# A change to a kernel

A Trainium2 kernel in Tile for eight cores. Each change is traced through the code before it is run; then its result is given, and at the end why.

## The inputs

From the reference program:

~~~python
kernel_name = 'mk_prb_d1_jaxref_r4_9857e3'
_drawn_inputs = setup_float32
def setup_float32(seed: int=0):
    np.random.seed(seed)
    _w = jnp.asarray
    def _L0_attn_setup():
        import jax, jax.numpy as jnp
        import numpy as np
        import math
        DIM, NHEAD, WINDOW = (256, 16, 128)
        DK = DIM // NHEAD
        key = jax.random.key(0)
        k1, k2, k3 = jax.random.split(key, 3)
        x = jax.random.normal(k1, (4, 512, DIM), dtype=jnp.float32)
        w_qkv = jax.random.normal(k2, (3 * DIM, DIM), dtype=jnp.float32) * (1.0 / math.sqrt(DIM))
        w_proj = jax.random.normal(k3, (DIM, DIM), dtype=jnp.float32) * (1.0 / math.sqrt(DIM))
        return {'x': x, 'w_qkv': w_qkv, 'w_proj': w_proj}
    _L0_attn_in = _L0_attn_setup()
    def _L0_ffn_setup():
        import jax, jax.numpy as jnp
        import numpy as np
        B, S, H, I, E, K = (2, 128, 256, 128, 64, 8)
        key = jax.random.key(0)
        ks = jax.random.split(key, 8)
        return {'hidden_states': jax.random.normal(ks[0], (B, S, H), dtype=jnp.float32), 'router_w': jax.random.normal(ks[1], (H, E), dtype=jnp.float32) * 0.02, 'shared_gate_w': jax.random.normal(ks[2], (H, I), dtype=jnp.float32) * 0.02, 'shared_up_w': jax.random.normal(ks[3], (H, I), dtype=jnp.float32) * 0.02, 'shared_down_w': jax.random.normal(ks[4], (I, H), dtype=jnp.float32) * 0.02, 'expert_gate_k': jax.random.normal(ks[5], (E, H, I), dtype=jnp.float32) * 0.02, 'expert_up_k': jax.random.normal(ks[6], (E, H, I), dtype=jnp.float32) * 0.02, 'expert_down_k': jax.random.normal(ks[7], (E, I, H), dtype=jnp.float32) * 0.02}
    _L0_ffn_in = _L0_ffn_setup()
    _d = {'L0_attn_x': _L0_attn_in['x'], 'L0_attn_w_qkv': _L0_attn_in['w_qkv'], 'L0_attn_w_proj': _L0_attn_in['w_proj'], 'L0_ffn_router_w': _L0_ffn_in['router_w'], 'L0_ffn_shared_gate_w': _L0_ffn_in['shared_gate_w'], 'L0_ffn_shared_up_w': _L0_ffn_in['shared_up_w'], 'L0_ffn_shared_down_w': _L0_ffn_in['shared_down_w'], 'L0_ffn_expert_gate_k': _L0_ffn_in['expert_gate_k'], 'L0_ffn_expert_up_k': _L0_ffn_in['expert_up_k'], 'L0_ffn_expert_down_k': _L0_ffn_in['expert_down_k']}
    _x0 = _d['L0_attn_x']
    _d['L0_attn_x'] = jax.random.normal(jax.random.fold_in(jax.random.key(0), 1), (4, 1024, 256), dtype=_x0.dtype)
    del _x0
    return _d
def setup_float32(seed=0):
    import zlib
    import numpy as np
    out = dict(_drawn_inputs(seed))
    spreads = {}
    factors = {'L0_ffn_router_w': 8.0,
     'L0_ffn_shared_gate_w': 4.846,
     'L0_ffn_shared_up_w': 4.784,
     'L0_ffn_shared_down_w': 4.809,
     'L0_ffn_expert_gate_k': 8.0,
     'L0_ffn_expert_up_k': 8.0,
     'L0_ffn_expert_down_k': 8.0}
    for name, (base, spread) in spreads.items():
        noise = np.random.default_rng([zlib.crc32(name.encode()), seed]).standard_normal(out[name].shape)
        drawn = base * np.exp(spread * noise) if base else spread * noise
        out[name] = jnp.asarray(drawn.astype(out[name].dtype))
    for name, factor in factors.items():
        out[name] = (out[name] * factor).astype(out[name].dtype)
    return out
def setup_inputs():
    return {k: jnp.asarray(v).astype(jnp.bfloat16) for k, v in setup_float32(0).items()}
~~~

## The kernel

This version passes the check below.

~~~python
import ml_dtypes
import numpy as np
import concourse.bass as bass
from concourse import mybir
from concourse.libnrt import (
    PhysicalAddress,
    get_dma_mask_from_physical,
    logical_to_physical_core_id,
)
from concourse.kernels.custom_comms.operand import DstId, remote_transfer
BF = mybir.dt.bfloat16
F32 = mybir.dt.float32
ALU = mybir.AluOpType
ACT = mybir.ActivationFunctionType
AX = mybir.AxisListType
POOL = mybir.EngineType.Pool
SP = mybir.EngineType.SP
NB = 4
NKB = 5
E = 64
SL = 32
G = 16
SUM_MIN, SUM_MAX = 1e-25, 1e30
RING = 10
PROGRAM = """
    H 0 0; norm 2 V; norm 3 A; norm 4 A; D 0 0 0 A; D 0 0 1 A; H 1 0; xa 0 V; xa 1 V; D 1 0 0 V; D 1 0 1 A; q 0 A V; k 0 A;
    gate 0; exps 0; sl 0; up 0; top8 1; S 0 0; v 0 2 V; H 0 1; v 2 2 V; S 0 1; v 4 1 V; H 1 1; D 0 1 0 V; D 0 1 1 A; wts 0;
    S 0 2; D 1 1 0 A; D 1 1 1 A; acc 0; W 0 0; gate 1; q 1 A V; sl 1; W 1 0; S 1 0; down 0 0 A; down 0 1 V; N 0 0 V; ranks 1;
    exps 1; up 1; k 1 A; N 1 0 V; S 1 1; gate 2; W 0 1; sl 2; T 0; U 0; down 1 0 A; down 1 1 V; xm V; W 1 1; S 1 2; up 2;
    D 0 2 0 V; D 0 2 1 A; D 1 2 0 V; gate 3; S 2 0; sl 3; D 1 2 1 A; down 2 0 A; down 2 1 V; gate s; up 3; sl s; N 0 1 V;
    sc 0; up s; H 2 1; gate 4; S 2 1; sl 4; N 1 1 V; D 0 3 0 V; down 3 0 A; down 3 1 V; T 1; U 1; wts 1; up 4; D 0 3 1 A;
    H 3 1; S 2 2; sc 1; sh 0; D 1 3 0 V; gate 5; S 3 0; sl 5; D 1 3 1 A; down 4 0 A; down 4 1 V; W 2 1; D 2 3 0 V; up 5; T 2;
    U 2; sc 2; D 2 3 1 A; D 3 3 0 V; gate 6; S 3 1; sl 6; down 5 0 A; down 5 1 V; D 3 3 1 A; W 3 1; up 6; N 2 1 V; sc 3;
    H 2 0; S 3 2; gate 7; D 2 2 0 A; sl 7; H 3 0; down 6 0 A; down 6 1 V; wp; up 7; N 3 1 V; W 2 0; sc 4; D 2 2 1 A;
    D 3 2 0 A; gate 8; D 3 2 1 A; sl 8; T 3; down 7 0 A; down 7 1 V; U 3; up 8; W 3 0; D 2 1 0 A; sc 5; D 2 1 1 A; early 5;
    gate 9; early 4; sl 9; on V; down 8 0 A; down 8 1 A; D 3 1 0 A; up 9; D 3 1 1 A; pr 0; sc 6; N 2 0 V; D 2 0 0 A; gate 10;
    D 2 0 1 A; sl 10; down 9 0 A; down 9 1 A; D 3 0 0 A; up 10; D 3 0 1 A; sc 7; N 3 0 V; send0; gate 11; down 10 0 A; sl 11;
    down 10 1 A; chk; up 11; gate 12; acc 1; sl 12; down 11 0 A; down 11 1 A; sh 1; up 12; pr 1; sc 8; sc 9; chk2; gate 13;
    down 12 0 A; sl 13; down 12 1 A; up 13; chk3; sc 10; sc 11; gate 14; down 13 0 A; sl 14; down 13 1 V; up 14; sc 12;
    gof 15 0; down 14 0 A; uof 15 0; flag; gof 15 1; down 14 1 V; sc 13; dof 15 0; uof 15 1; sco 14 0 0; sco 15 0 1; ev1 0;
    dof 15 1; sco 14 1 0; sco 15 1 1; ev1 1;
"""
def input_shard_spec():
    return {"L0_attn_x": (("core_a", "core_b"), None, None)}
def kernel(tc, ins, outs):
    nc = tc.nc
    x = ins["L0_attn_x"]
    w_qkv, w_proj = ins["L0_attn_w_qkv"], ins["L0_attn_w_proj"]
    w_r = ins["L0_ffn_router_w"]
    sg, su, sd = (ins["L0_ffn_shared_gate_w"], ins["L0_ffn_shared_up_w"], ins["L0_ffn_shared_down_w"])
    eg, eu, ed = (ins["L0_ffn_expert_gate_k"], ins["L0_ffn_expert_up_k"], ins["L0_ffn_expert_down_k"])
    out = outs[0]
    tri = np.triu(np.ones((128, 128), np.float32), 1)
    iota_np = np.broadcast_to(np.repeat(np.arange(SL) - 128.0, 4)[None, :], (128, SL * 4)).astype(np.float32)
    c_fix = nc.inline_tensor(np.concatenate([np.eye(128, dtype=np.float32), tri, iota_np], 1).astype(ml_dtypes.bfloat16), name="c_fix")
    flip = np.stack([np.eye(128), np.eye(128)[::-1]], 0)
    c_flip = nc.inline_tensor(np.ascontiguousarray(flip).astype(ml_dtypes.bfloat16), name="c_flip")
    hm = np.zeros((128, 2), np.float32)
    for p in range(128):
        hm[p, (p // 16) % 2] = 0.25
    c_hm = nc.inline_tensor(hm, name="c_hm")
    pid_s = nc.sync.partition_id()
    h_s = nc.sync.snap(pid_s % 2)
    with (
        tc.sbuf_pool(name="w", bufs=1) as wp,
        tc.sbuf_pool(name="c", bufs=1) as cp,
        tc.sbuf_pool(name="r", bufs=2) as rp,
        tc.psum_pool(name="acc", bufs=1) as accp,
        tc.psum_pool(name="ps", bufs=1) as ps,
    ):
        BANKS = {"m": 7}
        def pst(shape, dt=F32, name="ps", tag="m"):
            return ps.tile(shape, dt, tag=tag, name=name, bufs=BANKS[tag])
        pe = tc.manual_schedule(engines={mybir.EngineType.PE, mybir.EngineType.DVE, mybir.EngineType.Activation, POOL})
        pe.__enter__()
        A_, V_ = nc.scalar.copy, nc.vector.tensor_copy
        ones = cp.tile([128, 128], BF, name="ones")
        nc.vector.memset(ones[:], 1.0)
        warm = cp.tile([128, 8], F32, name="warm")
        nc.scalar.activation(out=warm[:], in_=ones[:, 0:8], func=ACT.Exp)
        fix = cp.tile([128, 384], BF, name="fix")
        nc.scalar.dma_start(out=fix[:], in_=c_fix[:, :])
        ident, triu, iot = fix[:, 0:128], fix[:, 128:256], fix[:, 256:384]
        h_a = nc.scalar.snap(nc.scalar.partition_id() % 2)
        xs = cp.tile([128, NKB, 256], BF, name="xs")
        wr = cp.tile([128, 2, E], BF, name="wr")
        hmask = cp.tile([128, 2], F32, name="hmask")
        scratch = cp.tile([128, 4096], BF, name="scratch", tag="every")
        wq_raw = scratch[:, 0:1536].rearrange("p (a c) -> p a c", a=6)
        pmt = cp.tile([128, 128], BF, name="pmt")
        def load_x(j):
            eng, h = ((nc.sync, h_s), (nc.scalar, h_a))[j > 2]
            off = h * (896 - 256 * j) + j * 128
            eng.dma_start(out=xs[:, j, :], in_=x[0, bass.ds(off, 128), :])
        for j in (0, 1, 2, 3, 4):
            load_x(j)
        nc.sync.dma_start(out=pmt[:], in_=c_flip[bass.ds(h_s, 1), :, :].rearrange("o p a -> (o p) a"))
        pm = pmt[:]
        nc.gpsimd.dma_start(out=wr[:], in_=w_r.rearrange("(a p) e -> p a e", p=128))
        mhalf = cp.tile([128, NKB], F32, name="mhalf")
        nc.gpsimd.memset(mhalf[:], -0.5)
        va = cp.tile([128, NKB, 16, 17], BF, name="va")
        nc.gpsimd.memset(va[:], 1.0)
        nc.gpsimd.dma_start(out=wq_raw, in_=w_qkv.rearrange("(a p) e -> p a e", p=128))
        nc.gpsimd.dma_start(out=hmask[:], in_=c_hm[:, :])
        wp_raw = scratch[:, 1536:2048].rearrange("p (a c) -> p a c", a=2)
        wsg = cp.tile([128, 2, 128], BF, name="wsg")
        wsu = cp.tile([128, 2, 128], BF, name="wsu")
        wsd = cp.tile([128, 256], BF, name="wsd")
        wg_t, wu_t, wd_t = [None] * G, [None] * G, [None] * G
        def load_group(g, slot, eng=nc.sync):
            for lst, src, nm in ((wg_t, eg, "wg"), (wu_t, eu, "wu")):
                t = wp.tile([128, 4, 2, 128], BF, name=f"{nm}{g}", tag=f"{nm}{slot}")
                eng.dma_start(out=t[:], in_=src[4 * g:4 * g + 4].rearrange("e (p a) i -> p e a i", a=2))
                lst[g] = t
            t = wp.tile([128, 4, 256], BF, name=f"wd{g}", tag=f"wd{slot}")
            eng.dma_start(out=t[:], in_=ed[4 * g:4 * g + 4].rearrange("e i c -> i e c"))
            wd_t[g] = t
        def load_group_early(g):
            t = rp.tile([128, 4, 11, 128], BF, name="pt", tag="pt")
            v = t[:].rearrange("p r i k -> p (r i k)")
            for i, (lst, src) in enumerate(((wg_t, eg), (wu_t, eu))):
                lst[g] = v[:, 1024 * i:1024 * i + 1024].rearrange("p (e a i) -> p e a i", e=4, a=2)
                nc.sync.dma_start(out=lst[g], in_=src[4 * g:4 * g + 4].rearrange("e (p a) i -> p e a i", a=2))
            wd_t[g] = v[:, 2048:3072].rearrange("p (e c) -> p e c", e=4)
            nc.sync.dma_start(out=wd_t[g], in_=ed[4 * g:4 * g + 4].rearrange("e i c -> i e c"))
        for g in range(RING):
            load_group(g, g)
            if g == 3:
                nc.sync.dma_start(out=wp_raw, in_=w_proj.rearrange("(a p) e -> p a e", p=128))
                nc.sync.dma_start(out=wsg[:], in_=sg.rearrange("(p a) i -> p a i", a=2))
                nc.sync.dma_start(out=wsu[:], in_=su.rearrange("(p a) i -> p a i", a=2))
                nc.sync.dma_start(out=wsd[:], in_=sd[:, :])
        def spin(n):
            junk = pst([128, 512], F32, "junk", "m")
            for _ in range(n):
                nc.tensor.matmul(junk[:, 0:128], lhsT=ones[:], rhs=ones[:], start=True, stop=True)
        spin(32)
        st6 = cp.tile([128, NKB, 6], F32, name="st6")
        mv = cp.tile([128, NKB, 2], F32, name="mv")
        rstd = cp.tile([128, NKB], F32, name="rstd")
        veps = cp.tile([128, NKB], F32, name="veps")
        negm = cp.tile([128, NKB], F32, name="negm")
        nmr = cp.tile([128, NKB], F32, name="nmr")
        nrs = cp.tile([128, NKB], F32, name="nrs")
        xn = cp.tile([128, NKB, 256], BF, name="xn")
        xT = scratch[:, 2048:3072].rearrange("p (a t) -> p a t", a=2)
        ssum = cp.tile([128, E], F32, name="ssum")
        wT = cp.tile([128, 2, 768], BF, name="wT")
        lps = {}
        def stats(js, agg=()):
            for j in js:
                nc.vector.bn_stats(out=st6[:, j, :], in_=xs[:, j, :])
            for j in agg or js:
                nc.vector.bn_aggr(out=mv[:, j, :], in_=st6[:, j, :])
        def scales(lo, hi):
            sl = slice(lo, hi)
            nc.vector.tensor_scalar(out=veps[:, sl], in0=mv[:, sl, 1], scalar1=1e-5, scalar2=None, op0=ALU.add)
            nc.gpsimd.tensor_tensor(out=rstd[:, sl], in0=veps[:, sl], in1=mhalf[:, sl], op=ALU.pow)
            nc.vector.tensor_scalar(out=negm[:, sl], in0=mv[:, sl, 0], scalar1=-1.0, scalar2=None, op0=ALU.mult)
        def scales2(lo, hi):
            sl = slice(lo, hi)
            nc.vector.tensor_tensor(out=nmr[:, sl], in0=negm[:, sl], in1=rstd[:, sl], op=ALU.mult)
            nc.vector.tensor_scalar(out=nrs[:, sl], in0=rstd[:, sl], scalar1=-1.0, scalar2=None, op0=ALU.mult)
        def norm(j, ev):
            if ev is A_:
                nc.scalar.activation(out=xn[:, j, :], in_=xs[:, j, :], func=ACT.Identity, scale=rstd[:, j:j + 1], bias=nmr[:, j:j + 1])
            else:
                nc.vector.tensor_scalar(out=xn[:, j, :], in0=xs[:, j, :], scalar1=mv[:, j, 0:1], scalar2=rstd[:, j:j + 1],
                                  op0=ALU.subtract, op1=ALU.mult)
        def turn_x(p):
            tp = pst([128, 2, 256], BF, "tpx")
            for j in range(2):
                for a in range(2):
                    nc.tensor.transpose(tp[:, a, j * 128:(j + 1) * 128], xs[:, 2 * p + j, a * 128:(a + 1) * 128], ident)
            A_(out=xT[:, :, 256 * p:256 * p + 256], in_=tp[:])
        def logits(p):
            t = lps[p] = pst([128, 2, E], F32, "lps")
            for j in range(2):
                b = 2 * p + j
                for a in range(2):
                    nc.tensor.matmul(t[:, j, :], lhsT=xT[:, a, b * 128:(b + 1) * 128], rhs=wr[:, a, :], start=(a == 0), stop=(a == 1))
        def sum_wr():
            sps = pst([128, E], F32, "sps")
            for a in range(2):
                nc.tensor.matmul(sps[:], lhsT=ones[:], rhs=wr[:, a, :], start=(a == 0), stop=(a == 1))
            A_(out=ssum[:], in_=sps[:])
        def turn_w(a, ev):
            tp = pst([128, 768], BF, "tpw")
            for o in range(6):
                nc.tensor.transpose(tp[:, o * 128:(o + 1) * 128], wq_raw[:, o, a * 128:(a + 1) * 128], ident)
            ev(out=wT[:, a, :], in_=tp[:])
        xa = cp.tile([128, 2, 640], BF, name="xa")
        def turn_xa(a, ev):
            tp = pst([128, 640], BF, "tpa")
            for j in range(NKB):
                nc.tensor.transpose(tp[:, j * 128:(j + 1) * 128], xn[:, j, a * 128:(a + 1) * 128], pm)
            ev(out=xa[:, a, :], in_=tp[:])
        lg = cp.tile([128, NB, E], F32, name="lg")
        lr = cp.tile([128, NB, E], F32, name="lr")
        m8 = cp.tile([128, NB, 8], F32, name="m8")
        sig = cp.tile([128, NB, E], F32, name="sig")
        mask = cp.tile([128, NB, E], BF, name="mask")
        rm = cp.tile([128, NB, E], BF, name="rm")
        def top8(p, between=None):
            for b in (2 * p, 2 * p + 1):
                nc.vector.scalar_tensor_tensor(out=lg[:, b, :], in0=ssum[:], scalar=negm[:, b:b + 1], in1=lps[p][:, b - 2 * p, :],
                                               op0=ALU.mult, op1=ALU.add)
            for b in (2 * p, 2 * p + 1):
                nc.vector.max(out=m8[:, b, :], in_=lg[:, b, :])
            if between:
                between[0](*between[1:])
            for b in (2 * p, 2 * p + 1):
                nc.vector.match_replace(out=lr[:, b, :], in_to_replace=m8[:, b, :], in_values=lg[:, b, :], imm_value=-3.0e38)
            bs = slice(2 * p, 2 * p + 2)
            nc.vector.tensor_tensor(out=mask[:, bs], in0=lr[:, bs], in1=lg[:, bs], op=ALU.not_equal)
        def ranks(p):
            bs = slice(2 * p, 2 * p + 2)
            rps = pst([128, 2, E], F32, "rps")
            nc.tensor.matmul(rps[:].rearrange("p b e -> p (b e)"), lhsT=triu, rhs=mask[:, bs].rearrange("p b e -> p (b e)"), start=True, stop=True)
            nc.vector.scalar_tensor_tensor(out=rm[:, bs], in0=mask[:, bs], scalar=-128.0, in1=rps[:], op0=ALU.mult, op1=ALU.add)
        turn_x(0)
        stats((0, 1))
        scales(0, 2)
        nc.vector.bn_stats(out=st6[:, 2, :], in_=xs[:, 2, :])
        sum_wr()
        spin(10)
        logits(0)
        turn_x(1)
        top8(0, (scales2, 0, 2))
        norm(0, A_)
        norm(1, A_)
        turn_w(0, A_)
        turn_w(1, A_)
        logits(1)
        stats((3, 4), (2, 3, 4))
        scales(2, 5)
        spin(8)
        ranks(0)
        spin(24)
        ss, sws = {}, {}
        def one_hot(b, c2):
            s = ss[b, c2] = rp.tile([128, 8, SL, 4], BF, name="s", tag="s", bufs=4)
            gs = slice(8 * c2, 8 * c2 + 8)
            rb = rm[:, b, :].rearrange("p (g j) -> p g j", j=4)[:, gs].unsqueeze(2).to_broadcast([128, 8, SL, 4])
            ib = iot.rearrange("p (s j) -> p s j", j=4).unsqueeze(1).to_broadcast([128, 8, SL, 4])
            nc.vector.tensor_tensor(out=s[:], in0=rb, in1=ib, op=ALU.is_equal)
        def weighted(b, c2):
            sw = sws[b, c2] = rp.tile([128, 8, 4, SL], BF, name="sw", tag="sw", bufs=4)
            gs = slice(8 * c2, 8 * c2 + 8)
            wb = wgt[:, b, :].rearrange("p (g j) -> p g j", j=4)[:, gs].unsqueeze(3).to_broadcast([128, 8, 4, SL])
            nc.gpsimd.tensor_tensor(out=sw[:], in0=ss[b, c2][:].rearrange("p g s j -> p g j s"), in1=wb, op=ALU.mult)
        ws = cp.tile([128, NB, E], F32, name="ws")
        wsum = cp.tile([128, NB], F32, name="wsum")
        winv = cp.tile([128, NB], F32, name="winv")
        wgt = cp.tile([128, NB, E], BF, name="wgt")
        def weights(p):
            bs = slice(2 * p, 2 * p + 2)
            nc.vector.tensor_scalar(out=sig[:, bs], in0=sig[:, bs], scalar1=1.0, scalar2=None, op0=ALU.add)
            nc.vector.reciprocal(out=sig[:, bs], in_=sig[:, bs])
            nc.vector.tensor_tensor(out=ws[:, bs], in0=sig[:, bs], in1=mask[:, bs], op=ALU.mult)
            nc.vector.tensor_reduce(out=wsum[:, bs], in_=ws[:, bs], axis=AX.X, op=ALU.add)
            nc.vector.tensor_scalar(out=winv[:, bs], in0=wsum[:, bs], scalar1=1e-9, scalar2=None, op0=ALU.add)
            nc.vector.reciprocal(out=winv[:, bs], in_=winv[:, bs])
            nc.vector.tensor_tensor(out=wgt[:, bs], in0=ws[:, bs], in1=winv[:, bs].unsqueeze(2).to_broadcast([128, 2, E]), op=ALU.mult)
        def exps(p):
            for b in (2 * p, 2 * p + 1):
                nc.scalar.activation(out=sig[:, b, :], in_=lg[:, b, :], func=ACT.Exp, scale=nrs[:, b:b + 1])
        qm = [[cp.tile([128, 512], BF, name=f"qm{t}{par}") for par in range(2)] for t in range(2)]
        kT = cp.tile([128, 2, 640], BF, name="kT")
        def proj_q(t, *evs):
            q = pst([128, 512], F32, "q", "m")
            for a in range(2):
                nc.tensor.matmul(q[:], lhsT=wT[:, a, t * 128:(t + 1) * 128], rhs=xa[:, a, 0:512], start=(a == 0), stop=(a == 1))
            for par, ev in enumerate(evs):
                if ev is A_:
                    nc.scalar.activation(out=qm[t][par][:], in_=q[:], func=ACT.Copy, scale=hmask[:, par:par + 1])
                else:
                    nc.vector.tensor_scalar(out=qm[t][par][:], in0=q[:], scalar1=hmask[:, par:par + 1], scalar2=None, op0=ALU.mult)
        def proj_k(t, ev):
            for lo, hi in ((0, 512), (512, 640)):
                k = pst([128, hi - lo], F32, "k", "m")
                for a in range(2):
                    nc.tensor.matmul(k[:], lhsT=wT[:, a, 256 + t * 128:256 + (t + 1) * 128], rhs=xa[:, a, lo:hi], start=(a == 0), stop=(a == 1))
                ev(out=kT[:, t, lo:hi], in_=k[:])
        def proj_v(j0, n, ev):
            v = pst([128, n, 256], F32, "v", "m")
            for j in range(n):
                for a in range(2):
                    nc.tensor.matmul(v[:, j, :], lhsT=xa[:, a, (j0 + j) * 128:(j0 + j + 1) * 128], rhs=wT[:, a, 512:768], start=(a == 0), stop=(a == 1))
            ev(out=va[:, j0:j0 + n, :, 0:16], in_=v[:].rearrange("p j (h d) -> p j h d", d=16))
        xg = [cp.tile([128, 2, E, 2, SL], BF, name=f"xg{i}", tag=f"xg{i}") for i in range(2)]
        stt = cp.tile([128, NB, G, 128], BF, name="stt")
        def gather(b, c, a, ev):
            gp = pst([128, 4, SL, 4], F32, "gp", "m")
            nc.tensor.matmul(gp[:].rearrange("p g s j -> p (g s j)"), lhsT=xn[:, b, :].rearrange("p (c a) -> p c a", a=2)[:, :, a],
                             rhs=ss[b, c // 2][:, 4 * (c % 2):4 * (c % 2) + 4, :, :].rearrange("p g s j -> p (g s j)"), start=True, stop=True)
            ev(out=xg[b // 2][:, a, 16 * c:16 * c + 16, b % 2, :].rearrange("p (g j) s -> p g j s", j=4),
               in_=gp[:].rearrange("p g s j -> p g j s"))
        def turn(b, c2, ev):
            tq = pst([128, 8, 128], BF, "tq", "m")
            for g in range(8):
                nc.tensor.transpose(tq[:, g, :], sws[b, c2][:, g, :, :].rearrange("p j s -> p (j s)"), ident)
            ev(out=stt[:, b, 8 * c2:8 * c2 + 8, :], in_=tq[:])
        on = cp.tile([128, NB, 256], BF, name="on")
        rca = cp.tile([128, 4, NB, 4], F32, name="rca")
        PB = [(1, 0), (1, 1), (1, 2), (2, 1), (2, 2), (2, 3), (3, 2), (3, 3), (0, 1), (4, 3), (0, 0)]
        FILLS = [[(0, 1, 0, 3), (3, 2, 1, 1)], [(0, 2, 2, 2), (2, 3, 2, 2)], [(0, 0, 1, 1), (1, 4, 3, 1), (2, 0, 0, 1)]]
        pts, ovs = {}, {}
        def scores(qd, f):
            t, par = qd // 2, qd % 2
            if f == 0:
                pts[qd] = rp.tile([128, 4, 11, 128], BF, name="pt", tag="pt")
            pt = pts[qd]
            n = 4 if f < 2 else 3
            sc = [pst([128, n, 128], F32, "sc", "m") for _ in range(4)]
            for pos, j, q0, nq in FILLS[f]:
                for r in range(4):
                    nc.tensor.matmul(sc[r][:, pos:pos + nq, :].rearrange("p i q -> p (i q)"), lhsT=kT[32 * r:32 * r + 32, t, j * 128:(j + 1) * 128],
                                     rhs=qm[t][par][32 * r:32 * r + 32, q0 * 128:(q0 + nq) * 128], start=True, stop=True, tile_position=(32 * r, 0))
            for r in range(4):
                nc.scalar.activation(out=pt[:, r, 4 * f:4 * f + n, :], in_=sc[r][:], func=ACT.Exp)
            for kind in (0, 2):
                idx = [i for i in range(4 * f, 4 * f + n) if i % 3 == kind]
                v = pt[:, :, idx[0]:idx[-1] + 1:3, :] if len(idx) > 1 else pt[:, :, idx[0], :]
                sign = 1 if kind == 0 else -1
                nc.gpsimd.affine_select(out=v, in_=v, pattern=[[0, 4]] + [[0, n] for n in [len(idx)] if n > 1] + [[sign, 128]], compare_op=ALU.is_ge, fill=0.0,
                                        base=0, channel_multiplier=-sign)
        def attend(qd):
            t, par = qd // 2, qd % 2
            o = pst([128, 512], F32, "o", "m")
            ov = o[:, 0:272].rearrange("p (q h d) -> p q h d", q=4, h=4)
            for qi in range(NB):
                parts = [(i, j) for i, (j, q) in enumerate(PB) if q == qi]
                for r in range(4):
                    for n, (i, j) in enumerate(parts):
                        nc.tensor.matmul(ov[:, qi, r, :], lhsT=pts[qd][:, r, i, :], rhs=va[:, j, 8 * t + 2 * r + par, :],
                                         start=(n == 0), stop=(n == len(parts) - 1))
            ovs[qd] = ov
        def heads(qd):
            t, par = qd // 2, qd % 2
            ov, rc = ovs[qd], rca[:, qd]
            dst = on[:].rearrange("p b (t r two d) -> p b t r two d", t=2, r=4, two=2)[:, :, t, :, par, :]
            nc.vector.reciprocal(out=rc, in_=ov[:, :, :, 16])
            nc.vector.tensor_tensor(out=dst, in0=ov[:, :, :, 0:16], in1=rc.unsqueeze(3).to_broadcast([128, NB, 4, 16]), op=ALU.mult)
        acc = [None] * NB
        def new_acc(p):
            if p == 0:
                t = accp.tile([128, 512], F32, name="acc0", tag="acc")
                acc[0:2] = t[:, 0:256], t[:, 256:512]
                nc.tensor.matmul(t[:], lhsT=ident, rhs=xs[:, 0:2, :].rearrange("p b c -> p (b c)"), start=True, stop=False, skip_group_check=True)
                return
            for b, (pool, tag) in ((2, (accp, "acc")), (3, (ps, "m"))):
                t = pool.tile([128, 512], F32, name=f"acc{b}", tag=tag, bufs=1 if pool is accp else BANKS["m"])
                acc[b] = t[:, 0:256]
                nc.tensor.matmul(acc[b], lhsT=ident, rhs=xs[:, b, :], start=True, stop=False, skip_group_check=True)
        def accum(b, lhsT, rhs, stop=False):
            nc.tensor.matmul(acc[b], lhsT=lhsT, rhs=rhs, start=False, stop=stop, skip_group_check=True)
        sact = cp.tile([128, 512], BF, name="sact")
        sls, ths, glin = {}, {}, {}
        def glu_gate(key, gps, silu):
            sl = sls[key] = rp.tile([128, 512], BF, name="sl", tag="sl")
            if silu:
                nc.scalar.activation(out=sl[:], in_=gps[:], func=ACT.Silu)
                return
            th = ths[key] = rp.tile([128, 512], F32, name="th", tag="th", bufs=1)
            nc.scalar.activation(out=th[:], in_=gps[:], func=ACT.Tanh, scale=0.5)
            glin[key] = gps
        def glu_half(key):
            if key in glin:
                nc.vector.scalar_tensor_tensor(out=sls[key][:], in0=ths[key][:], scalar=1.0, in1=glin[key][:], op0=ALU.add, op1=ALU.mult)
        def glu_up(key, ups, out):
            nc.vector.scalar_tensor_tensor(out=out, in0=sls[key][:], scalar=0.5 if key in glin else 1.0, in1=ups[:], op0=ALU.mult, op1=ALU.mult)
        xm = cp.tile([128, 2, 512], BF, name="xm")
        def turn_xn(ev):
            tp = pst([128, 2, 512], BF, "tpm", "m")
            for j in range(NB):
                for a in range(2):
                    nc.tensor.transpose(tp[:, a, j * 128:(j + 1) * 128], xn[:, j, :].rearrange("p (c a) -> p c a", a=2)[:, :, a], ident)
            ev(out=xm[:], in_=tp[:])
        def shared_gate():
            gps = pst([128, 512], F32, "sgp", "m")
            for a in range(2):
                nc.tensor.matmul(gps[:], lhsT=wsg[:, a, :], rhs=xm[:, a, :], start=(a == 0), stop=(a == 1))
            glu_gate("s", gps, False)
        def shared_up():
            ups = pst([128, 512], F32, "sup", "m")
            for a in range(2):
                nc.tensor.matmul(ups[:], lhsT=wsu[:, a, :], rhs=xm[:, a, :], start=(a == 0), stop=(a == 1))
            glu_up("s", ups, sact[:])
        wpT = cp.tile([128, 2, 256], BF, name="wpT")
        def turn_wp():
            tp = pst([128, 2, 256], BF, "tpp", "m")
            for a in range(2):
                for o in range(2):
                    nc.tensor.transpose(tp[:, a, o * 128:(o + 1) * 128], wp_raw[:, o, a * 128:(a + 1) * 128], ident)
            V_(out=wpT[:], in_=tp[:])
        oT = cp.tile([128, 2, 512], BF, name="oT")
        def turn_on(ev):
            tp = pst([128, 2, 512], BF, "tpo", "m")
            for j in range(NB):
                for a in range(2):
                    nc.tensor.transpose(tp[:, a, j * 128:(j + 1) * 128], on[:, j, a * 128:(a + 1) * 128], pm)
            ev(out=oT[:], in_=tp[:])
        def add_shared(p, last=False):
            for b in (2 * p, 2 * p + 1):
                accum(b, sact[:, b * 128:(b + 1) * 128], wsd[:], last)
        def add_proj(p, last=False):
            for b in (2 * p, 2 * p + 1):
                for a in range(2):
                    accum(b, oT[:, a, b * 128:(b + 1) * 128], wpT[:, a, :], last and a == 1)
        acts, ys = {}, {}
        K = G // 2
        order = [(0, k) for k in range(K)] + [(1, k) for k in range(K - 1, -1, -1)]
        def expert_in(dst, ws_, p, k):
            for j in range(8):
                for a in range(2):
                    nc.tensor.matmul(dst[:, 64 * j:64 * j + 64], lhsT=ws_[2 * k + j // 4][:, j % 4, a, :],
                                     rhs=xg[p][:, a, 8 * k + j, :, :].rearrange("p b s -> p (b s)"),
                                     start=(a == 0), stop=(a == 1))
        def gate(m):
            if m == "s":
                return shared_gate()
            gps = pst([128, 512], F32, "gps", "m")
            expert_in(gps, wg_t, *order[m])
            glu_gate(m, gps, m in silus)
        def up(m):
            if m == "s":
                return shared_up()
            p, k = order[m]
            ups = pst([128, 512], F32, "ups", "m")
            expert_in(ups, wu_t, p, k)
            acts[m] = rp.tile([128, 8, 2, SL], BF, name="act", tag="act")
            glu_up(m, ups, acts[m][:].rearrange("p j b s -> p (j b s)"))
        def down(m, gg, ev):
            p, k = order[m]
            yp = pst([128, 2, 256], F32, "yp", "m")
            for bb in range(2):
                for j in range(4):
                    nc.tensor.matmul(yp[32 * j:32 * j + 32, bb, :], lhsT=acts[m][:, 4 * gg + j, bb, :], rhs=wd_t[2 * k + gg][:, j, :],
                                     start=True, stop=True, tile_position=(0, 32 * j))
            y = rp.tile([128, 2, 256], BF, name="y", tag="y", bufs=8)
            ev(out=y[:], in_=yp[:])
            ys[m, gg] = y
            if gg:
                for g in (2 * k, 2 * k + 1) if p == 0 else (2 * k + 1, 2 * k):
                    to = g + RING if p == 0 else g - RING - 2
                    if 0 <= to < G:
                        load_group(to, g % RING)
        def scatter(m, last=False):
            p, k = order[m]
            for bb in range(2):
                for gg in range(2):
                    accum(2 * p + bb, stt[:, 2 * p + bb, 2 * k + gg, :], ys[m, gg][:, bb, :], stop=last and gg == 1)
        every = {}
        def gather_out(ev, b0, nb, cc, eng, engines):
            (recv,) = cc.sems
            for arm in tc.SwitchCoreId(engines, n=256):
                r = arm.logical % 8
                base = arm.logical - r
                phys = [logical_to_physical_core_id(base + i, arm.node_id_4, trn_type="TRN2") for i in range(8)]
                pa = PhysicalAddress.from_phys(phys[0], node_id=arm.node_id_4)
                masks = [get_dma_mask_from_physical(q, phys[0]) for q in phys]
                if r:
                    cc.remote_dma_fused([remote_transfer(dst_ids=[DstId(rid=pa.rid, pnc=pa.pnc)], dma_engine_mask=masks[r],
                                                         remote_sem=recv.sem, src=ev[:, 0, :], dst=ev[:, r, :])])
                else:
                    def store(s, n0, j):
                        src = ev.rearrange("p (n two) (j c) -> p n two j c", two=2, c=256)[:, n0:, s, j]
                        dst = out.rearrange("n (j p) c -> p n j c", p=128)
                        dst = dst[:, :, ::-1, :] if s else dst
                        eng.dma_start(out=dst[:, n0:, b0 + j], in_=src)
                    early = nb == 1
                    if early:
                        eng.dma_start(out=out[0, 128 * b0:128 * b0 + 128, :], in_=ev[:, 0, :])
                    cc.wait_entry_barrier(synchronizes=[ev[:, 1:, :]])
                    cc.wait_inc(recv, sum(bin(m).count("1") for m in masks[1:]), acquire=[ev[:, 1:, :]])
                    for s in range(2):
                        for j in range(nb):
                            store(s, 1 if early and s == 0 else 0, j)
        bad = cp.tile([128, 2], F32, name="bad")
        bad16 = cp.tile([128, 16], BF, name="bad16")
        mine = cp.tile([16, 8], BF, name="mine")
        theirs = cp.tile([16, 8, 8], BF, name="theirs")
        total = cp.tile([16, 1], F32, name="total")
        flag = cp.tile([16, 1], mybir.dt.int32, name="flag")
        def check_own():
            j0 = rp.tile([128, NB, E], BF, name="j0", tag="j0", bufs=1)
            nc.vector.scalar_tensor_tensor(out=j0[:], in0=rm[:], scalar=float(SL - 128), in1=mask[:], op0=ALU.is_ge, op1=ALU.mult, accum_out=bad[:, 0:1])
            ok = rp.tile([128, 64], F32, name="ok", tag="ok", bufs=1)
            j1 = rp.tile([128, 64], F32, name="j1", tag="j1", bufs=1)
            rcf = rca[:].rearrange("p a b c -> p (a b c)")
            nc.vector.tensor_scalar(out=ok[:], in0=rcf, scalar1=1.0 / SUM_MAX, scalar2=None, op0=ALU.is_ge)
            nc.vector.scalar_tensor_tensor(out=j1[:], in0=rcf, scalar=1.0 / SUM_MIN, in1=ok[:], op0=ALU.is_le, op1=ALU.mult, accum_out=bad[:, 1:2])
            nc.vector.scalar_tensor_tensor(out=bad16[:], in0=bad[:, 0:1].to_broadcast([128, 16]), scalar=64.0, in1=bad[:, 1:2].to_broadcast([128, 16]),
                                           op0=ALU.add, op1=ALU.subtract)
        def check_sum():
            f = pst([16, 8], F32, "f", "m")
            nc.tensor.matmul(f[:], lhsT=bad16[:], rhs=ones[:, 0:8], start=True, stop=True)
            V_(out=mine[:], in_=f[:])
        def check_all():
            with tc.collective(replica_groups=[list(range(8))], shared_outs=[theirs[:]], sems=1, stream=2) as cc:
                (recv,) = cc.sems
                cc.remote_dma_broadcast_einops(theirs[:], mine[:], remote_sem=recv, repeat="R p f -> S p R f")
                cc.wait_inc(recv, 16, acquire=[theirs[:]])
        def check_flag():
            nc.vector.tensor_reduce(out=total[:], in_=theirs[:].rearrange("p r f -> p (r f)"), axis=AX.X, op=ALU.add)
            nc.vector.tensor_copy(out=flag[:], in_=total[:])
        def safe_attention():
            mk = rp.tile([128, 3, 128], F32, name="mk", tag="th", bufs=1)
            nc.gpsimd.memset(mk[:], 0.0)
            for i, sign in ((0, 1), (2, -1)):
                nc.gpsimd.affine_select(out=mk[:, i, :], in_=mk[:, i, :], pattern=[[sign, 128]], compare_op=ALU.is_ge, fill=-1e30,
                                        base=0, channel_multiplier=-sign)
            for qd in range(4):
                t, par = qd // 2, qd % 2
                pts[qd] = rp.tile([128, 4, 11, 128], BF, name="pt", tag="pt")
                for r in range(4):
                    for qi in range(NB):
                        j0 = max(qi - 1, 0)
                        n = qi + 2 - j0
                        sc = pst([128, 512], F32, "sc", "m")
                        nc.tensor.matmul(sc[:, 0:128 * n], lhsT=qm[t][par][32 * r:32 * r + 32, qi * 128:(qi + 1) * 128],
                                         rhs=kT[32 * r:32 * r + 32, t, j0 * 128:(j0 + n) * 128], start=True, stop=True, tile_position=(32 * r, 0))
                        sm = rp.tile([128, 512], F32, name="sm", tag="s", bufs=4)
                        nc.vector.tensor_tensor(out=sm[:, 0:128 * n], in0=sc[:, 0:128 * n],
                                                in1=mk[:].rearrange("p i k -> p (i k)")[:, 128 * (3 - n):384], op=ALU.add)
                        mx = rp.tile([128, 1], F32, name="mx", tag="mx")
                        nc.vector.tensor_reduce(out=mx[:], in_=sm[:, 0:128 * n], axis=AX.X, op=ALU.max)
                        nc.vector.tensor_scalar(out=mx[:], in0=mx[:], scalar1=-1.0, scalar2=None, op0=ALU.mult)
                        pr = rp.tile([128, 512], BF, name="pr", tag="sl")
                        nc.scalar.activation(out=pr[:, 0:128 * n], in_=sm[:, 0:128 * n], func=ACT.Exp, bias=mx[:])
                        tq = pst([128, 4, 128], BF, "tq", "m")
                        for i in range(n):
                            nc.tensor.transpose(tq[:, i, :], pr[:, 128 * i:128 * i + 128], ident)
                        for i in range(n):
                            nc.vector.tensor_copy(out=pts[qd][:, r, PB.index((j0 + i, qi)), :], in_=tq[:, i, :])
                attend(qd)
                heads(qd)
            turn_on(V_)
        def safe_way():
            facc = cp.tile([128, 4096], F32, name="facc", tag="xg0")
            wf = cp.tile([128, 4096], F32, name="wf", tag="xg1")
            nc.vector.tensor_copy(out=wf[:, 0:NB * E], in_=wgt[:].rearrange("p b e -> p (b e)"))
            safe_attention()
            for b in range(NB):
                o = pst([128, 512], F32, "o", "m")
                nc.tensor.matmul(o[:, 0:256], lhsT=ident, rhs=xs[:, b, :], start=True, stop=False)
                nc.tensor.matmul(o[:, 0:256], lhsT=sact[:, b * 128:(b + 1) * 128], rhs=wsd[:], start=False, stop=False)
                for a in range(2):
                    nc.tensor.matmul(o[:, 0:256], lhsT=oT[:, a, b * 128:(b + 1) * 128], rhs=wpT[:, a, :], start=False, stop=(a == 1))
                nc.vector.tensor_copy(out=facc[:, 256 * b:256 * b + 256], in_=o[:, 0:256])
            for g in range(G):
                load_group(g, g % RING, nc.gpsimd)
                for j in range(4):
                    gps, ups = pst([128, 512], F32, "gps", "m"), pst([128, 512], F32, "ups", "m")
                    for dst, w in ((gps, wg_t), (ups, wu_t)):
                        for a in range(2):
                            nc.tensor.matmul(dst[:], lhsT=w[g][:, j, a, :], rhs=xm[:, a, :], start=(a == 0), stop=(a == 1))
                    glu_gate("f", gps, True)
                    act = rp.tile([128, 512], BF, name="act", tag="act")
                    glu_up("f", ups, act[:])
                    for b in range(NB):
                        y = pst([128, 512], F32, "yf", "m")
                        nc.tensor.matmul(y[:, 0:256], lhsT=act[:, b * 128:(b + 1) * 128], rhs=wd_t[g][:, j, :], start=True, stop=True)
                        fa = facc[:, 256 * b:256 * b + 256]
                        c = b * E + 4 * g + j
                        nc.vector.scalar_tensor_tensor(out=fa, in0=y[:, 0:256], scalar=wf[:, c:c + 1], in1=fa, op0=ALU.mult, op1=ALU.add)
            for p in range(2):
                ev = cp.tile([128, 8, 512], BF, name=f"every{2 + p}", tag="every")
                nc.vector.tensor_copy(out=ev[:, 0, :], in_=facc[:, 512 * p:512 * p + 512])
                with tc.collective(replica_groups=[list(range(8))], shared_outs=[ev[:, 1:, :]], sems=1, stream=3 + p) as cc:
                    gather_out(ev[:], 2 * p, 2, cc, nc.gpsimd, [POOL])
        def send0():
            ev = cp.tile([128, 8, 512], BF, name="every0", tag="every")
            nc.scalar.copy(out=ev[:, 0, 0:256], in_=acc[0])
            nc.vector.tensor_copy(out=ev[:, 0, 256:512], in_=acc[1])
            with tc.collective(replica_groups=[list(range(8))], shared_outs=[ev[:, 1:, :]], sems=1) as cc:
                gather_out(ev[:], 0, 2, cc, nc.gpsimd, [POOL])
        def evac1(i):
            if not i:
                every[1] = cp.tile([128, 2, 8, 256], BF, name="every1", tag="every")
            (V_, A_)[i](out=every[1][:, i, 0, :], in_=acc[2 + i])
        def send1(i):
            ev = every[1][:, i]
            with tc.collective(replica_groups=[list(range(8))], shared_outs=[ev[:, 1:, :]], sems=1, stream=(1, 5)[i]) as cc:
                gather_out(ev, 2 + i, 1, cc, (nc.sync, nc.scalar)[i], [POOL, SP] + [mybir.EngineType.Activation] * i)
        def expert_in_of(dst, ws_, m, bb):
            p, k = order[m]
            for j in range(8):
                for a in range(2):
                    nc.tensor.matmul(dst[:, 32 * j:32 * j + 32], lhsT=ws_[2 * k + j // 4][:, j % 4, a, :],
                                     rhs=xg[p][:, a, 8 * k + j, bb, :], start=(a == 0), stop=(a == 1))
        def gate_of(m, bb):
            gps = pst([128, 256], F32, "gps", "m")
            expert_in_of(gps, wg_t, m, bb)
            sl = sls[m, bb] = rp.tile([128, 512], BF, name="sl", tag="sl")
            nc.scalar.activation(out=sl[:, 0:256], in_=gps[:], func=ACT.Silu)
        def up_of(m, bb):
            ups = pst([128, 256], F32, "ups", "m")
            expert_in_of(ups, wu_t, m, bb)
            act = acts[m, bb] = rp.tile([128, 512], BF, name="act", tag="act")
            nc.vector.tensor_tensor(out=act[:, 0:256], in0=sls[m, bb][:, 0:256], in1=ups[:], op=ALU.mult)
        def down_of(m, bb):
            k = order[m][1]
            for gg in range(2):
                yp = pst([128, 256], F32, "yp", "m")
                for j in range(4):
                    nc.tensor.matmul(yp[32 * j:32 * j + 32, :], lhsT=acts[m, bb][:, 32 * (4 * gg + j):32 * (4 * gg + j) + 32], rhs=wd_t[2 * k + gg][:, j, :],
                                     start=True, stop=True, tile_position=(0, 32 * j))
                y = ys[m, "of", bb, gg] = rp.tile([128, 512], BF, name="y", tag="y", bufs=8)
                (A_, V_)[gg](out=y[:, 0:256], in_=yp[:])
        def scatter_of(m, bb, last=False):
            p, k = order[m]
            b = 2 * p + bb
            for gg in range(2):
                rhs = ys[m, "of", bb, gg][:, 0:256] if (m, "of", bb, gg) in ys else ys[m, gg][:, bb, :]
                accum(b, stt[:, b, 2 * k + gg, :], rhs, stop=bool(last) and gg == 1)
        units = {
            "H": one_hot, "norm": norm, "xa": turn_xa, "D": gather, "q": proj_q, "k": proj_k, "v": proj_v, "S": scores, "T": attend,
            "U": heads, "gate": gate, "sl": glu_half, "up": up, "down": down, "early": load_group_early, "sc": scatter, "acc": new_acc,
            "send0": send0, "W": weighted, "N": turn, "top8": top8, "ranks": ranks, "exps": exps, "wts": weights, "xm": turn_xn,
            "wp": turn_wp, "on": turn_on, "sh": add_shared, "pr": add_proj, "chk": check_own, "chk2": check_sum, "chk3": check_all,
            "flag": check_flag, "gof": gate_of, "uof": up_of, "dof": down_of, "sco": scatter_of, "ev1": evac1, "spin": spin,
        }
        word = lambda w: {"A": A_, "V": V_}.get(w) or (int(w) if w.isdigit() else w)
        program = [[word(w) for w in u.split()] for u in PROGRAM.replace("\n", " ").split(";") if u.strip()]
        last_exp = max(i for i, u in enumerate(program) if u[0] in ("S", "exps") or u == ["gate", "s"])
        silus = {u[1] for i, u in enumerate(program) if u[0] == "gate" and i > last_exp}
        for u in program:
            if u[0] == "sc" and order[u[1]][0] == 0 or u[0] in ("sh", "pr") and u[1] == 0:
                ends = u
        ends.append(True)
        scales2(2, 5)
        for name, *args in program:
            units[name](*args)
        pe.__exit__(None, None, None)
        send1(0)
        send1(1)
        unsafe = nc.values_load(flag[0:1, 0:1], min_val=0, max_val=1 << 24)
        with tc.If(unsafe > 0):
            safe_way()
~~~

## The check

Each version is built for the chip and then run in the instruction-level simulator with its race detector on. The run must end, and the outputs must be finite and agree with the reference within bounds. A version can fail by a data race, a semaphore race, a deadlock, NaN or inf, wrong values, a read of memory that it has not written, or a refusal by the build. The simulator fills memory that was never written with NaN and refuses most reads of bytes that still belong to an earlier tile. Tile gives a tile its slot at its first write; tiles of one tag take their slots in the order in which the code first writes them, while other ready work may be reordered; a deadlock over slots is found when the kernel is built.

## Change 1, to the kernel above

~~~diff
--- before.py
+++ after.py
@@ -23,21 +23,21 @@
 SUM_MIN, SUM_MAX = 1e-25, 1e30
 RING = 10
 PROGRAM = """
-    H 0 0; norm 2 V; norm 3 A; norm 4 A; D 0 0 0 A; D 0 0 1 A; H 1 0; xa 0 V; xa 1 V; D 1 0 0 V; D 1 0 1 A; q 0 A V; k 0 A;
-    gate 0; exps 0; sl 0; up 0; top8 1; S 0 0; v 0 2 V; H 0 1; v 2 2 V; S 0 1; v 4 1 V; H 1 1; D 0 1 0 V; D 0 1 1 A; wts 0;
-    S 0 2; D 1 1 0 A; D 1 1 1 A; acc 0; W 0 0; gate 1; q 1 A V; sl 1; W 1 0; S 1 0; down 0 0 A; down 0 1 V; N 0 0 V; ranks 1;
-    exps 1; up 1; k 1 A; N 1 0 V; S 1 1; gate 2; W 0 1; sl 2; T 0; U 0; down 1 0 A; down 1 1 V; xm V; W 1 1; S 1 2; up 2;
-    D 0 2 0 V; D 0 2 1 A; D 1 2 0 V; gate 3; S 2 0; sl 3; D 1 2 1 A; down 2 0 A; down 2 1 V; gate s; up 3; sl s; N 0 1 V;
-    sc 0; up s; H 2 1; gate 4; S 2 1; sl 4; N 1 1 V; D 0 3 0 V; down 3 0 A; down 3 1 V; T 1; U 1; wts 1; up 4; D 0 3 1 A;
-    H 3 1; S 2 2; sc 1; sh 0; D 1 3 0 V; gate 5; S 3 0; sl 5; D 1 3 1 A; down 4 0 A; down 4 1 V; W 2 1; D 2 3 0 V; up 5; T 2;
-    U 2; sc 2; D 2 3 1 A; D 3 3 0 V; gate 6; S 3 1; sl 6; down 5 0 A; down 5 1 V; D 3 3 1 A; W 3 1; up 6; N 2 1 V; sc 3;
-    H 2 0; S 3 2; gate 7; D 2 2 0 A; sl 7; H 3 0; down 6 0 A; down 6 1 V; wp; up 7; N 3 1 V; W 2 0; sc 4; D 2 2 1 A;
-    D 3 2 0 A; gate 8; D 3 2 1 A; sl 8; T 3; down 7 0 A; down 7 1 V; U 3; up 8; W 3 0; D 2 1 0 A; sc 5; D 2 1 1 A; early 5;
-    gate 9; early 4; sl 9; on V; down 8 0 A; down 8 1 A; D 3 1 0 A; up 9; D 3 1 1 A; pr 0; sc 6; N 2 0 V; D 2 0 0 A; gate 10;
-    D 2 0 1 A; sl 10; down 9 0 A; down 9 1 A; D 3 0 0 A; up 10; D 3 0 1 A; sc 7; N 3 0 V; send0; gate 11; down 10 0 A; sl 11;
-    down 10 1 A; chk; up 11; gate 12; acc 1; sl 12; down 11 0 A; down 11 1 A; sh 1; up 12; pr 1; sc 8; sc 9; chk2; gate 13;
-    down 12 0 A; sl 13; down 12 1 A; up 13; chk3; sc 10; sc 11; gate 14; down 13 0 A; sl 14; down 13 1 V; up 14; sc 12;
-    gof 15 0; down 14 0 A; uof 15 0; flag; gof 15 1; down 14 1 V; sc 13; dof 15 0; uof 15 1; sco 14 0 0; sco 15 0 1; ev1 0;
+    H 1 0; exps 0; H 0 0; norm 2 A; norm 4 V; D 1 0 0 A; D 1 0 1 A; norm 3 V; D 0 1 1 A; D 1 1 1 A; H 0 1; D 1 1 0 A; H 1 1;
+    xa 0 V; xa 1 V; D 0 0 1 A; wts 0; D 0 2 0 A; D 0 0 0 A; W 1 0; W 0 0; top8 1; D 0 3 0 A; v 2 2 A; k 0 A; xm V; q 0 A V;
+    gate 1; D 1 3 1 A; sl 1; v 0 2 A; ranks 1; up 1; acc 0; gate 0; W 1 1; S 0 1; sl 0; D 0 1 0 V; up 0; N 1 0 V; H 3 1;
+    W 0 1; gate 2; D 1 3 0 A; sl 2; S 0 0; wp; D 1 2 1 V; down 1 0 V; D 1 2 0 A; D 0 2 1 V; D 0 3 1 V; exps 1; S 0 2; k 1 V;
+    down 1 1 A; H 3 0; N 0 0 V; v 4 1 A; H 2 1; S 1 1; q 1 V V; sc 1; S 1 2; D 3 2 0 V; up 2; D 2 3 1 V; gate 4; sl 4; S 1 0;
+    down 0 0 V; T 0; U 0; down 0 1 V; down 2 0 A; D 3 1 0 V; S 2 0; D 2 2 0 V; up 4; N 1 1 V; N 0 1 V; D 3 3 1 A; D 3 0 0 V;
+    S 2 2; sc 0; D 3 2 1 V; S 2 1; T 1; U 1; down 2 1 V; gate 3; down 4 0 V; down 4 1 V; sl 3; S 3 2; H 2 0; sc 2; gate 6;
+    up 3; sl 6; S 3 0; T 2; sc 4; U 2; S 3 1; wts 1; up 6; D 3 3 0 V; down 3 0 A; gate s; down 3 1 V; W 3 1; gate 7; sl s;
+    up s; gate 5; D 2 1 0 V; T 3; D 2 1 1 V; down 6 0 A; sc 3; W 2 1; U 3; up 5; D 2 2 1 A; down 6 1 A; up 7; D 2 3 0 A;
+    down 5 0 V; sc 6; down 5 1 A; gate 11; gate 8; down 7 0 V; up 11; gate 9; D 3 0 1 V; D 2 0 1 A; down 11 0 V; down 7 1 V;
+    up 8; down 11 1 V; sl 11; W 2 0; sc 5; sl 9; D 3 1 1 A; on V; sc 7; up 9; W 3 0; N 2 1 V; early 4; N 3 0 A; down 9 0 A;
+    pr 0; chk; D 2 0 0 V; down 8 0 V; gate 12; gate 10; N 3 1 V; early 5; down 8 1 A; chk2; sh 0; sl 10; send0; up 10;
+    down 9 1 A; sl 8; acc 1; up 12; gate 13; pr 1; sc 11; sl 5; N 2 0 A; down 10 0 A; down 10 1 A; down 12 0 A; gate 14;
+    down 12 1 V; sc 9; chk3; up 13; sl 12; up 14; sc 8; down 13 0 A; sh 1; sc 12; down 13 1 A; sc 10; sl 7; sl 13; sl 14;
+    gof 15 0; down 14 0 V; uof 15 0; flag; gof 15 1; down 14 1 A; sc 13; dof 15 0; uof 15 1; sco 14 0 0; sco 15 0 1; ev1 0;
     dof 15 1; sco 14 1 0; sco 15 1 1; ev1 1;
 """
 def input_shard_spec():
@@ -309,7 +309,7 @@
         pts, ovs = {}, {}
         def scores(qd, f):
             t, par = qd // 2, qd % 2
-            if f == 0:
+            if qd not in pts:
                 pts[qd] = rp.tile([128, 4, 11, 128], BF, name="pt", tag="pt")
             pt = pts[qd]
             n = 4 if f < 2 else 3
~~~

### Trace

1. Hunk by hunk.
   - Hunk 1 replaces the `PROGRAM` string. It reorders the units and moves some evacuations between `A` and `V`. It touches the rings `s` (4), `sw` (4), `sl` (2), `act` (2), `th` (1), `y` (8), `pt` (2), the PSUM tag `m` (7 banks), `acc` (1), the weight slots, and the set `silus`.
   - Hunk 2 changes `if f == 0:` to `if qd not in pts:`. It touches the allocation of `pts[qd]`.

2. Is every unit still present? The H units are 10, 00, 01, 11, 31, 30, 21, 20, so all eight.
   - D for b=0 has 011, 001, 020, 000, 030, 010, 021, 031. D for b=1 has 100, 101, 111, 110, 131, 130, 121, 120. D for b=2 has 231, 220, 210, 211, 221, 230, 201, 200. D for b=3 has 320, 310, 331, 300, 321, 330, 301, 311. That is 32 in total.
   - W and N have eight each, S has twelve, and T and U have four each. `down` 0..14 has both halves, `sc` 0..13 are all there, and so are `sh`, `pr`, `acc`, `exps`, `wts` for both p. The set is complete.

3. Hunk 2: the first S of each quad is now `S 0 1`, `S 1 1`, `S 2 0`, `S 3 2`. Under the old test `S 0 1` would have hit a missing key; the new test allocates on whichever comes first. Each f writes only `pt[:, r, 4 * f:4 * f + n, :]`, and the `affine_select` index lists stay within the same range, so the order of f is free. T 0 follows S 01, 00, 02. T 1 follows S 11, 12, 10. T 2 follows S 20, 22, 21. T 3 follows S 32, 30, 31. No block of `pt` is read unwritten.

4. Can ring `pt` (2) stall? The order is pts0, pts1, pts2 (`S 2 0`, after `T 0`), pts3 (`S 3 2`, after `T 1`), early 4 (after T 2 and T 3), early 5. Every releasing unit stands earlier in the program, so this closes.

5. Producers at the head of the program. `scales2(2,5)` runs before the loop, so `norm 2 A` has `nmr`, while `norm 4 V` and `norm 3 V` need only `mv` and `rstd`. `xa` follows all three norms, as does `xm V`. `exps 0` reads `lg` from `top8(0)` and `nrs` from `scales2(0,2)`, both in the prologue. `top8 1` precedes `ranks 1`, which precedes `H 3 1`. `exps 1` precedes `wts 1`, which precedes `W 3 1`. `q 1 V V` and `k 1 V` precede `S 2 0`. The three `v` units precede `T 0`. These close.

6. Do the gates have their tokens? Gate m reads experts 8k..8k+7, which is chunk c=k//2 for both b and both a.
   - Gates 1 and 0 need c=0: 100, 101, 001, 000 all precede.
   - Gate 2 needs c=1; the last one, `D 0 1 0 V`, stands just before `up 0`, ahead of gate 2.
   - Gate 4 needs c=2; `D 1 2 0 A` and `D 0 2 1 V` come a row earlier. Gate 6 needs c=3: 020's neighbours 030, 131, 130, 031 precede.
   - Gate 11 (p=1, k=4) needs c=2: 320, 220, 321, 221 precede. Gates 8 and 9 need c=3: 231, 331, 330, 230 precede.
   - Gates 12 and 13 need c=1; the last is `D 3 1 1 A`, before gate 12. Gate 14 and `gof 15` need c=0; the last is `D 2 0 0 V`, before gate 12.

7. Ring `s` (4). The fifth tile `H 3 1` can replace ss[1,0], whose readers 100, 101, 111, 110 and `W 1 0` precede. The sixth, `H 3 0`, replaces ss[0,0], whose last reader `D 0 1 0` precedes. The seventh, `H 2 1`, replaces ss[1,1], read by 121, 120, 131, 130 and `W 1 1`, all earlier. The eighth, `H 2 0`, replaces ss[0,1], last read by 021, 031 and `W 0 1`. Ring `sw`: `W 3 1` is fifth, after N 10, 00, 11, 01. Both close.

8. `th` (one slot): would a second Tanh gate precede its `sl`? The last exp-like unit is `gate s`, so gates 7, 5, 11, 8, 9, 12, 10, 13, 14 use Silu and their `sl` units do nothing. The Tanh gates pair as g1 sl1, g0 sl0, g2 sl2, g4 sl4, g3 sl3, g6 sl6, gs sls, with no overlap. `glu_up` picks 0.5 or 1.0 by `key in glin`, so the arithmetic follows the choice. The oddly late `sl 5`, `sl 7`, `sl 8` are harmless.

9. `sl` (2). Live pairs are s,7; 7,5; 11,8; 8,9; 12,10; 13,14. `up s` stands before gate 5, `up 11` before gate 9, `up 12` before gate 13. There are never three.

10. `act` (2). The order is 1, 0, 2, 4, 3, 6, 5, 7, 11, 8, 9, 10, 12, 13, 14, then the two halves of 15.
   - `up 2` follows `down 1 1`; `up 4` follows `down 0 1`; `up 3` follows `down 2 1`; `up 6` follows `down 4 1`.
   - `up 7` stands directly after `down 6 1`; `up 8` after `down 7 1`; `up 9` after `down 11 1`; `up 10` after `down 8 1`; `up 12` after `down 9 1`.
   - `uof 15 0` needs act 13, freed by `down 13 1`, and `uof 15 1` needs act 14, freed by `down 14 1`. This closes.

11. `y` (8). Numbering the writes from 0, write 23 (`down 10 1`) needs a free slot; `sc 7` and `sc 11` stand before it. Write 26 (`down 13 0`) needs a free slot; `sc 9` precedes. Write 27 needs one too; `sc 8` precedes. Write 30 needs one too; `sc 10` precedes. No stall.

12. Weight slots. `down 1 1` now loads groups 12, 13 before `down 0 1` loads 10, 11; the slots (2, 3 and 0, 1) are distinct. `down 2 1` loads 14, 15 into 4, 5. Gate 6 follows 12, 13; gate 5 follows 10, 11; gate 7 follows 14, 15. `down 8 1` reloads 3, 2 in slots 5, 4 after the last reads for m=7 and m=8, before gate 14. `down 9 1` reloads 1, 0 after m=6 and m=9, before `gof 15 0`. Gate 13 follows `early 4` and `early 5`, and groups 4, 5 had their last earlier read in m=2.

13. PSUM `m`. Long holders are `lps[1]` until `top8 1`, Tanh gate tiles until `sl`, `o` until U, and acc[3] from `acc 1`. Is the longer hold of `lps[1]` fatal? The original also allocates more than seven tiles before `top8 1`, so other banks must serve meanwhile; one held bank leaves six. The heaviest point, gate 0 with `S 0 1` before `sl 0`, holds 1+4. T 3 to U 3 has two allocations between. No bank need waits on a later unit.

14. Accumulators. `acc 0` precedes `sc 1`, and sc 1, 0, 2, 4, 3, 6, 5, 7, `pr 0`, `sh 0` all precede `send0`. `ends` becomes `sh 0`, whose `last` sets stop. The c2=0 turns N 10, 00 precede `sc 1`; N 11, 01 precede `sc 4`; N 21, 31 precede `sc 11`; N 30, 20 precede `sc 12`. `acc 1` follows `send0`, so the single `acc` bank is free, and precedes `pr 1`. `wp` and the other scratch readers precede `send0`, which takes the `every` slot.

15. Checks and engines. `chk` follows U 3 and `ranks 1`; `chk2` and `chk3` follow in order, `chk3` still after `send0`, and `flag` after `chk3`. In `PROGRAM`, no W or `affine_select` comes after the waits of `send0` on Pool. The moved evacuations put PSUM reads on ScalarE or VectorE, both allowed by the Trainium skill (PSUM page); they write SBUF in patterns with at most three free dimensions.

16. Weighing. No missing producer, early read or slot cycle was found. The riskiest access is the out-of-order `S 0 1` write into `pts[0]`, closed by `if qd not in pts:`. Next is `down 10 1` on ring `y`, closed by `sc 7` and `sc 11` ahead of it. The forecast is a pass, with the residual risk in the builder's slot handling.

Verdict before the run: it passes the check (chance of passing: 90 in 100).

### Result

The version passed the check.

## Why change 1 passed

A near version deadlocked:

~~~text
concourse.bass_interp.DeadlockException: Deadlock detected!
Tile wg14_1182 (needed by I-1183, InstDMACopy from kernel.py::114) is waiting for a slot of tag 'wg4' of pool 'w' (bufs=1); all of that tag's slots are held by wg4_170.
Tile wu14_1184 (needed by I-1185, InstDMACopy from kernel.py::114) is waiting for a slot of tag 'wu4' of pool 'w' (bufs=1); all of that tag's slots are held by wu4_172.
Tile wg3_1770 (needed by I-1771, InstDMACopy from kernel.py::114) is waiting for a slot of tag 'wg5' of pool 'w' (bufs=1); all of that tag's slots are held by wg15_1188.
[cut]
~~~

From that version to this one:

~~~diff
--- before.py
+++ after.py
@@ -24,20 +24,20 @@
 RING = 10
 PROGRAM = """
-    H 0 0; exps 0; norm 3 A; H 1 0; acc 0; D 0 0 0 A; norm 2 V; norm 4 V; H 1 1; D 0 1 1 A; D 1 0 1 A; D 0 0 1 V; D 1 0 0 A;
-    xa 0 V; xa 1 V; D 1 2 1 A; H 0 1; D 0 1 0 A; wts 0; top8 1; gate 0; W 0 0; W 1 0; k 1 A; q 0 A A; v 2 2 A; W 1 1;
-    D 1 1 1 A; sl 0; up 0; k 0 A; D 0 3 0 A; gate 1; xm V; D 1 1 0 A; sl 1; S 0 0; D 0 2 0 V; D 1 3 0 V; ranks 1; up 1;
-    gate 2; v 4 1 V; sl 2; S 0 2; D 1 2 0 V; wp; down 0 0 A; D 0 2 1 V; down 0 1 A; S 1 0; H 3 1; down 1 0 V; up 2;
-    D 1 3 1 A; q 1 V V; gate 3; W 0 1; S 0 1; sl 3; N 1 1 V; down 1 1 V; N 0 0 V; v 0 2 A; H 2 1; S 1 2; N 1 0 V; D 3 3 0 V;
-    gate s; sl s; up s; S 1 1; T 0; up 3; U 0; S 3 2; sc 0; D 0 3 1 V; down 3 0 V; gate 5; down 3 1 V; S 3 1; H 2 0; T 1;
-    sl 5; U 1; D 2 3 1 V; down 2 0 A; gate 4; down 2 1 V; exps 1; up 5; sl 4; S 3 0; sc 3; sc 2; D 2 1 0 V; S 2 1; D 2 2 1 V;
-    sh 0; down 5 0 V; N 0 1 V; up 4; D 3 3 1 A; down 5 1 V; H 3 0; S 2 0; sc 1; D 3 2 0 V; T 3; down 4 0 A; down 4 1 A;
-    wts 1; S 2 2; sc 5; D 2 3 0 V; gate 7; up 7; gate 6; gate 8; U 3; up 6; D 2 0 0 A; sc 4; T 2; U 2; down 7 0 V;
-    down 7 1 A; W 3 0; sl 8; up 8; D 2 2 0 V; D 3 1 0 A; D 2 1 1 A; D 3 0 0 A; down 6 0 V; gate 9; down 6 1 V; on A;
-    down 8 0 A; D 3 0 1 V; early 5; W 3 1; N 3 0 A; up 9; down 8 1 A; sc 6; sl 6; D 3 1 1 A; D 3 2 1 V; pr 0; sc 7; sl 9;
-    down 9 0 A; N 3 1 A; gate 12; W 2 1; send0; down 9 1 V; sl 12; gate 11; up 12; up 11; D 2 0 1 V; chk; N 2 1 A;
-    down 12 0 V; down 12 1 V; gate 10; gate 13; acc 1; sh 1; up 10; sl 11; down 11 0 V; down 11 1 V; up 13; sl 13; early 4;
-    sc 8; down 10 0 V; down 10 1 V; sc 9; gate 14; W 2 0; sl 14; N 2 0 A; sc 11; up 14; sc 10; chk2; chk3; down 13 0 A;
-    down 13 1 A; pr 1; sl 10; sl 7; sc 12; gof 15 0; down 14 0 A; uof 15 0; flag; gof 15 1; down 14 1 V; sc 13; dof 15 0;
-    uof 15 1; sco 14 0 0; sco 15 0 1; ev1 0; dof 15 1; sco 14 1 0; sco 15 1 1; ev1 1;
+    H 1 0; exps 0; H 0 0; norm 2 A; norm 4 V; D 1 0 0 A; D 1 0 1 A; norm 3 V; D 0 1 1 A; D 1 1 1 A; H 0 1; D 1 1 0 A; H 1 1;
+    xa 0 V; xa 1 V; D 0 0 1 A; wts 0; D 0 2 0 A; D 0 0 0 A; W 1 0; W 0 0; top8 1; D 0 3 0 A; v 2 2 A; k 0 A; xm V; q 0 A V;
+    gate 1; D 1 3 1 A; sl 1; v 0 2 A; ranks 1; up 1; acc 0; gate 0; W 1 1; S 0 1; sl 0; D 0 1 0 V; up 0; N 1 0 V; H 3 1;
+    W 0 1; gate 2; D 1 3 0 A; sl 2; S 0 0; wp; D 1 2 1 V; down 1 0 V; D 1 2 0 A; D 0 2 1 V; D 0 3 1 V; exps 1; S 0 2; k 1 V;
+    down 1 1 A; H 3 0; N 0 0 V; v 4 1 A; H 2 1; S 1 1; q 1 V V; sc 1; S 1 2; D 3 2 0 V; up 2; D 2 3 1 V; gate 4; sl 4; S 1 0;
+    down 0 0 V; T 0; U 0; down 0 1 V; down 2 0 A; D 3 1 0 V; S 2 0; D 2 2 0 V; up 4; N 1 1 V; N 0 1 V; D 3 3 1 A; D 3 0 0 V;
+    S 2 2; sc 0; D 3 2 1 V; S 2 1; T 1; U 1; down 2 1 V; gate 3; down 4 0 V; down 4 1 V; sl 3; S 3 2; H 2 0; sc 2; gate 6;
+    up 3; sl 6; S 3 0; T 2; sc 4; U 2; S 3 1; wts 1; up 6; D 3 3 0 V; down 3 0 A; gate s; down 3 1 V; W 3 1; gate 7; sl s;
+    up s; gate 5; D 2 1 0 V; T 3; D 2 1 1 V; down 6 0 A; sc 3; W 2 1; U 3; up 5; D 2 2 1 A; down 6 1 A; up 7; D 2 3 0 A;
+    down 5 0 V; sc 6; down 5 1 A; gate 11; gate 8; down 7 0 V; up 11; gate 9; D 3 0 1 V; D 2 0 1 A; down 11 0 V; down 7 1 V;
+    up 8; down 11 1 V; sl 11; W 2 0; sc 5; sl 9; D 3 1 1 A; on V; sc 7; up 9; W 3 0; N 2 1 V; early 4; N 3 0 A; down 9 0 A;
+    pr 0; chk; D 2 0 0 V; down 8 0 V; gate 12; gate 10; N 3 1 V; early 5; down 8 1 A; chk2; sh 0; sl 10; send0; up 10;
+    down 9 1 A; sl 8; acc 1; up 12; gate 13; pr 1; sc 11; sl 5; N 2 0 A; down 10 0 A; down 10 1 A; down 12 0 A; gate 14;
+    down 12 1 V; sc 9; chk3; up 13; sl 12; up 14; sc 8; down 13 0 A; sh 1; sc 12; down 13 1 A; sc 10; sl 7; sl 13; sl 14;
+    gof 15 0; down 14 0 V; uof 15 0; flag; gof 15 1; down 14 1 A; sc 13; dof 15 0; uof 15 1; sco 14 0 0; sco 15 0 1; ev1 0;
+    dof 15 1; sco 14 1 0; sco 15 1 1; ev1 1;
 """
 def input_shard_spec():
~~~

The most fragile place is the rebinding of groups 4 and 5. `load_group_early` puts a new view into `wg_t[g]`, `wu_t[g]` and `wd_t[g]`, so any unit traced before it still names the ring tile. Unit 13 is `order[13]` = (1, 2), which reads groups 4 and 5. Here `early 4` and `early 5` both stand before `gate 13`, so tiles 4 and 5 are last read in m=2. `down 2 1` can then load groups 14 and 15 into slots 4 and 5 for `gate 7`.

The near version has `early 5` early, but `gate 13` and `up 13` before `early 4`. Those two units therefore read `wg4_170` and `wu4_172`. Each tag has one slot, so `wg14_1182` and `wu14_1184` must wait for them. `gate 7`, which needs group 14, stands before `gate 13` in the manually ordered program: a cycle.

The message fits. Slot 5 did reach `wg15_1188`. `wg3_1770`, loaded by `down 8 1`, waits behind it, likely because units 7 and 8 never finish. The message names the slots; the late `early 4` comes from the code. The build found the cycle, so no program existed. The rule deciding it comes from the code (Python rebinding) and the message (one slot per tag).

The trace in hindsight. The forecast was right. Step 12 decided it: "Gate 13 follows `early 4` and `early 5`" is exactly the order that the near version breaks. Recounting confirms 32 gathers, the write numbers of ring `y`, the `act` order and the Silu set. Step 13 rested partly on a guess: it did not count the seven banks of tag `m` at every point, and leaned on the earlier kernel for the held `lps[1]`. The pass settles that doubt for the build, as it does the order of the `pt`, `s` and `sw` rings. Step 16 ranked `S 0 1` as the riskiest access, though the rebinding was the more fragile place. Behaviour on a chip: not run.

To carry over. When a reordered schedule moves a unit that rebinds a name to a new tile, check that every later-phase reader is traced after it. A reader left on the old single-slot tile blocks the reload that earlier work in the same engine order needs.
